# A change to a kernel

A Trainium2 kernel in raw Bass. Each change is traced through the code before it is run; then its result is given, and at the end why.

## The inputs

The reference program's inputs, by name, type and shape:

~~~text
x: float32 [12500, 64]
src: int32 [212500]
dst: int32 [212500]
edge_attr_16: float32 [212500, 16]
L0_gnn_enc_W: float32 [64, 64]
L0_gnn_enc_b: float32 [64]
L0_gnn_msg_W1: float32 [3, 144, 64]
L0_gnn_msg_b1: float32 [3, 64]
L0_gnn_msg_W2: float32 [3, 64, 64]
L0_gnn_msg_b2: float32 [3, 64]
L0_gnn_gru_Wih: float32 [3, 64, 192]
L0_gnn_gru_Whh: float32 [3, 64, 192]
L0_gnn_gru_bih: float32 [3, 192]
L0_gnn_gru_bhh: float32 [3, 192]
L0_gnn_ro_W1: float32 [64, 64]
L0_gnn_ro_b1: float32 [64]
L0_gnn_ro_W2: float32 [64, 64]
L0_gnn_ro_b2: float32 [64]
~~~

## The kernel

This version passes the check below. Parts that the changes do not touch are left out, as marked.

~~~python
import concourse.bass as bass
from concourse import mybir
from contextlib import ExitStack
F32 = mybir.dt.float32
BF16 = mybir.dt.bfloat16
I32 = mybir.dt.int32
U32 = mybir.dt.uint32
ALU = mybir.AluOpType
ACT = mybir.ActivationFunctionType
AX = mybir.AxisListType
LAYERS = 3
HID = 64
EDGE_DIM = 16
NODES = 12500
EDGES = 212500
EDGE_TILES = 8
STEP = EDGE_TILES * 128
STEPS = -(-EDGES // STEP)
WINDOW = 96
FEATS = WINDOW + EDGE_DIM
KEDGE = FEATS + 1
LOOP_STEPS = 8
LOOPS = STEPS // LOOP_STEPS
CHUNK = 468
CPART = CHUNK // 4
CHUNKS = -(-NODES // CHUNK)
LOOPED = CHUNKS - 1
HALF = LOOP_STEPS // 2
NPAD = CHUNKS * CHUNK
NWIN = NPAD + WINDOW
MAX_PASSES = NODES // WINDOW + 1
LAST_PART = (NODES - (CHUNKS - 1) * CHUNK) // 4
GATHER_SLOTS = 4
CREDIT = GATHER_SLOTS
PAIRS = CHUNKS // 2
X_PIECES = [(0, 2), (2, 10), (10, CHUNKS)]
assert CHUNKS == 2 * PAIRS + 1 and LOOPED == LOOPS
GRU_OPS = 6
NORM_OPS = 9
EPS = 1e-5
def build(nc, io):
    with ExitStack() as ctx:
        def sb(name, shape, dt=F32):
            return ctx.enter_context(nc.sbuf_tensor(name, shape, dt))
        def sem(name):
            return ctx.enter_context(nc.semaphore(name))
        p_tab = [nc.dram_tensor(f"p_tab{l}", [NPAD, HID], F32).ap() for l in range(LAYERS)]
        q_tab = [nc.dram_tensor(f"q_tab{l}", [NWIN, HID], F32).ap() for l in range(LAYERS)]
        range_tab = nc.dram_tensor("range_tab", [2, STEPS], F32).ap()
        ident = sb("ident", [128, 128], BF16)
        zeros = sb("zeros", [128, CHUNK])
        iota_i = sb("iota_i", [128, WINDOW], I32)
        stair_i = sb("stair_i", [1, STEPS], I32)
        stair = sb("stair", [1, STEPS])
        rungs_i = sb("rungs_i", [1, MAX_PASSES], I32)
        rungs = sb("rungs", [1, MAX_PASSES])
        enc_w = sb("enc_w", [HID, 2 * HID])
        enc_b = sb("enc_b", [128, 1])
        w1_nodes = sb("w1_nodes", [128, LAYERS, 2 * HID])
        w2t_b2 = sb("w2t_b2", [HID, LAYERS, HID + 1])
        wih = sb("wih", [HID, LAYERS, 3 * HID])
        gate_w = sb("gate_w", [128, LAYERS, 4 * HID])
# ... lines 63 to 73 left out
        rel = sb("rel", [128, STEPS, EDGE_TILES])
# ... lines 75 to 86 left out
        state = sb("state", [128, NWIN])
# ... lines 88 to 93 left out
        pick = [sb(f"pick{s}", [128, STEP]) for s in range(2)]
        source = sb("source", [128, LAYERS, 2, HID])
        pre = [sb(f"pre{s}", [128, EDGE_TILES, HID]) for s in range(2)]
        msg = [sb(f"msg{s}", [128, EDGE_TILES, HID + 1]) for s in range(2)]
        h_enc = [sb(f"h_enc{s}", [128, CHUNK]) for s in range(2)]
        chunk = sb("chunk", [128, CHUNK])
        chunk_deg = sb("chunk_deg", [128, CHUNK])
        zr = sb("zr", [128, CHUNK])
# ... lines 102 to 108 left out
        hid = sb("hid", [HID + 1, CHUNK])
# ... lines 110 to 120 left out
        bank = [ctx.enter_context(nc.psum_tensor(f"bank{i}", [128, 512], F32)) for i in range(5)]
        iota_ps = bank[0][:, 0:WINDOW]
        sum_ps = bank[1]
        zr_ps, n_ps, pq_ps = bank[2], bank[3], bank[4]
        hott_ps = ctx.enter_context(nc.psum_tensor("hott_ps", [128, STEP], BF16))
        pre_ps = [ctx.enter_context(nc.psum_tensor(f"pre_ps{s}", [128, EDGE_TILES, HID], F32)) for s in range(2)]
# ... lines 127 to 129 left out
        weights_in = sem("weights_in")
# ... lines 131 to 136 left out
        zero_rows = sem("zero_rows")
        zeroed = sem("zeroed")
        cleared = sem("cleared")
        sums_clear = sem("sums_clear")
        bias_ready = sem("bias_ready")
        x_in = [sem(f"x_in{q}") for q in range(len(X_PIECES))]
        enc_in = sem("enc_in")
        enc_ps = sem("enc_ps")
        enc_h = sem("enc_h")
        enc_kept = sem("enc_kept")
        enc_projected = sem("enc_projected")
        enc_staged = sem("enc_staged")
        stored = [sem(f"stored{s}") for s in range(2)]
# ... lines 150 to 153 left out
        hot_t_ready = sem("hot_t_ready")
        hot_ready = sem("hot_ready")
        flipped = sem("flipped")
        pick_ready = sem("pick_ready")
        combined = sem("combined")
        added = sem("added")
        msg_ready = sem("msg_ready")
        scattered = sem("scattered")
        summed = sem("summed")
        windows = sem("windows")
        window_step = sem("window_step")
        pass_read = sem("pass_read")
        chunk_in = sem("chunk_in")
        gates_ps = sem("gates_ps")
        zr_ready = sem("zr_ready")
        gru = sem("gru")
        n_ready = sem("n_ready")
# ... lines 171 to 179 left out
        out_done = sem("out_done")
        def done(k):
            return k + (CREDIT + 1)
        def slot_free(k, slots=2):
            return k + (CREDIT + 1 - slots)
        def single_free(k):
            return k + CREDIT
        def arrivals(k, s, each, slots=2):
            return (k - s) * (each // slots) + each
        def cols(c):
            return bass.ds(c * CHUNK, CHUNK)
        def before(l, c):
            return c + l * CHUNKS
# ... lines 193 to 197 left out
        def settle(eng):
            eng.sem_inc(pace, 1)
        def load_flags(eng):
            eng.wait_ge(windows, 1)
            return (eng.value_load(flags[0:1, 0:1], min_val=1, max_val=MAX_PASSES),
                    eng.value_load(flags[0:1, 1:2], min_val=0, max_val=STEPS + MAX_PASSES))
        def run_layer(eng, l, passes, slow, lead=None, front=None, back=None, trail=None, chunk_stage=None, end_pass=None,
                      end_passes=None):
            k0 = 0 if l == 0 else passes * (l * STEPS)
            last = k0 + passes * STEPS - 1
            def part(what, i, k, g, j):
                if what:
                    n = i * LOOP_STEPS + j
                    what(l, n, k + n, g + n, j % GATHER_SLOTS)
            def round_of_steps(i, k, g, with_chunks, first=False, final=False):
                for j in range(LOOP_STEPS):
                    if j + 2 < LOOP_STEPS or not final:
                        part(lead, i, k, g, j + 2)
                    if j + 1 < LOOP_STEPS or not final:
                        part(front, i, k, g, j + 1)
                    if j or not first:
                        part(trail, i, k, g, j - 1)
                    part(back, i, k, g, j)
                    if with_chunks and chunk_stage:
                        if not final:
                            chunk_stage(l, j, i - 1, k + i * LOOP_STEPS - 1)
                        else:
                            half = j // HALF
                            for stage_n in range(2 * (j % HALF), 2 * (j % HALF) + 2):
                                chunk_stage(l, stage_n, i - 1 + half, k + i * LOOP_STEPS + half * HALF - 1)
            def one_pass(k, g, with_chunks):
                part(lead, 0, k, g, 0)
                part(lead, 0, k, g, 1)
                part(front, 0, k, g, 0)
                round_of_steps(0, k, g, False, first=True)
                with eng.Fori(1, LOOPS - 1) as i:
                    round_of_steps(i, k, g, with_chunks)
                round_of_steps(LOOPS - 1, k, g, with_chunks, final=True)
                part(trail, LOOPS - 1, k, g, LOOP_STEPS - 1)
            with eng.If(slow == 0):
                one_pass(k0, l * STEPS, True)
            with eng.Else():
                with eng.Fori(0, passes) as w:
                    one_pass(k0 + w * STEPS, 0, False)
                    if end_pass:
                        end_pass(l, w, k0 + w * STEPS + (STEPS - 1))
                if end_passes:
                    end_passes(l)
                if chunk_stage:
                    with eng.Fori(0, LOOPED) as c:
                        for j in range(LOOP_STEPS):
                            chunk_stage(l, j, c, last)
            if chunk_stage:
                for j in range(LOOP_STEPS):
                    chunk_stage(l, j, LOOPED, last)
        def chunk_rows(table, c):
            rows = table.rearrange("(c p j) f -> c p j f", p=CPART, j=4)
            return rows[bass.ds(c, 1)].rearrange("o p j f -> (o p) j f")
        enc_h_ps = [zr_ps, n_ps]
        enc_pq_ps = [pq_ps, sum_ps]
        def pq_view(ps):
            return ps[0:CPART, :].rearrange("p (j t f) -> p j t f", j=4, t=2)
        block = ctx.enter_context(nc.Block())
        @block.sync
        def _(sp):
            for t in range(2):
                sp.dma_start(enc_w[:, t * HID:(t + 1) * HID], io["enc_W"]).then_inc(enc_in, 16)
            sp.dma_start(enc_b[HID:128, :], io["enc_b"]).then_inc(enc_in, 16)
            sp.dma_start(w1_nodes[HID:128], io["w1_nodes"]).then_inc(enc_in, 16)
            for q, (first, end) in enumerate(X_PIECES):
                piece = slice(first * CHUNK, end * CHUNK)
                sp.dma_start(state[0:HID, piece], io["x_t"][:, piece]).then_inc(x_in[q], 16)
                if q == 0:
                    sp.dma_start(dst_steps, io["dst_steps"]).then_inc(steps_in, 16)
            sp.dma_start(dst_i[:], io["dst"]).then_inc(dst_in, 16)
            def enc_store(c, s):
                sp.wait_ge(enc_staged, done(c))
                settle(sp)
                sp.dma_start(chunk_rows(p_tab[0], c), stage[s][:, 0]).then_inc(stored[s], 16)
                sp.dma_start(chunk_rows(q_tab[0][0:NPAD, :], c), stage[s][:, 1]).then_inc(stored[s], 16)
            with sp.Fori(0, PAIRS) as i:
                for s in range(2):
                    enc_store(i * 2 + s, s)
            enc_store(CHUNKS - 1, 0)
            sp.wait_ge(zeroed, 1)
            for l in range(LAYERS):
                sp.dma_start(q_tab[l][NPAD:NWIN, :], zeros[0:WINDOW, 0:HID]).then_inc(zero_rows, 16)
            passes, slow = load_flags(sp)
            def lead(l, m, k, g, s):
                sp.wait_ge(added, slot_free(k, GATHER_SLOTS))
                settle(sp)
                sp.dma_start(idx[s][:], io["src"][bass.ds(m, 1)].rearrange("o p g -> (o p) g")).then_inc(idx_in[s], 16)
            def front(l, m, k, g, s):
                s = s % 2
                if isinstance(m, int) and m == 0:
                    all_stored(sp, l)
                sp.wait_ge(combined, slot_free(k))
                settle(sp)
                sp.dma_start(pick[s][WINDOW:FEATS, :], io["edge_t"][bass.ds(m, 1)].rearrange("o d e -> (o d) e")).then_inc(edge_in[s], 16)
                base = sp.value_load(base_i[0:1, bass.ds(m, 1)], min_val=0, max_val=NODES)
                sp.dma_start(source[0:WINDOW, l, s, :], q_tab[l][bass.ds(base, WINDOW), :]).then_inc(edge_in[s], 16)
            def end_pass(l, w, k):
                sp.sem_inc(pass_read, 1)
                sp.wait_ge(windows, (passes + 1) * l + w + 2)
                settle(sp)
            def end_passes(l):
                sp.wait_ge(windows, (passes + 1) * (l + 1) + 1)
                settle(sp)
            def chunk_stage(l, j, c, last):
                if l == LAYERS - 1 and j == 2:
                    sp.wait_ge(norm, c * NORM_OPS + 1)
                    settle(sp)
                    sp.dma_start(x_rows[:], chunk_rows(io["x_pad"], c)).then_inc(xr_in, 16)
            sp.wait_ge(cleared, 1)
            sp.wait_ge(zero_rows, 16 * LAYERS)
            for l in range(LAYERS):
                run_layer(sp, l, passes, slow, lead, front, None, None, chunk_stage, end_pass, end_passes)
        @block.gpsimd
        def _(pool):
            nc.gpsimd.memset(ident[:], 1.0).then_inc(consts, 1)
            nc.gpsimd.iota(iota_i[:], pattern=[[1, WINDOW]], base=0, channel_multiplier=0)
            final = (LOOPS - 1) * LOOP_STEPS
            nc.gpsimd.iota(stair_i[:, 0:final], pattern=[[CHUNK, LOOPS - 1], [0, LOOP_STEPS]], base=0, channel_multiplier=0)
            nc.gpsimd.iota(stair_i[:, final:STEPS], pattern=[[CHUNK, 2], [0, HALF]], base=(LOOPS - 1) * CHUNK,
                           channel_multiplier=0)
            nc.gpsimd.iota(rungs_i[:], pattern=[[WINDOW, MAX_PASSES]], base=0, channel_multiplier=0)
            pool.wait_ge(consts, 1)
            nc.gpsimd.affine_select(out=ident[:], in_=ident[:], compare_op=ALU.is_equal, fill=0.0, base=0,
                                    pattern=[[-1, 128]], channel_multiplier=1).then_inc(consts, 1)
            pool.dma_start(w2t_b2[:], io["w2t_b2"]).then_inc(weights_in, 16)
            pool.dma_start(wih[:], io["wih"]).then_inc(weights_in, 16)
            pool.dma_start(bias_zr[:], io["bih"][0:128, :]).then_inc(weights_in, 16)
            pool.dma_start(bias_hzr[:], io["bhh"][0:128, :]).then_inc(weights_in, 16)
            pool.dma_start(bias_in[:], io["bih"][128:192, :]).then_inc(weights_in, 16)
            pool.dma_start(bias_hn[HID:128, :], io["bhh"][128:192, :]).then_inc(weights_in, 16)
            pool.wait_ge(reduced, 1)
            with nc.allow_non_contiguous_dma(reason="two numbers for each partition, once"):
                for k in range(2):
                    pool.dma_start(range_tab[k:k + 1, :].rearrange("o (p j) -> (o p) j", j=2),
                                   low_high[:, k, :]).then_inc(range_out, 16)
            pool.dma_start(ro_w1[HID:128, :], io["ro_W1"]).then_inc(weights_in, 16)
            pool.dma_start(ro_b1[:], io["ro_b1"]).then_inc(weights_in, 16)
            pool.wait_ge(range_out, 32)
            pool.dma_start(base_all[:], range_tab[0:1, :].to_broadcast([128, STEPS])).then_inc(range_in, 16)
            pool.dma_start(base_f[:], range_tab[0:1, :]).then_inc(range_in, 16)
            pool.dma_start(high_f[:], range_tab[1:2, :]).then_inc(range_in, 16)
            pool.dma_start(ro_w2b[:], io["ro_w2b"]).then_inc(weights_in, 16)
            for s in range(2):
                pool.dma_start(source[WINDOW:KEDGE, :, s, :], io["w1_edge"]).then_inc(weights_in, 16)
            pool.wait_ge(setup, 1)
            pool.dma_start(gate_w[HID:128, :, 0:2 * HID], io["whh"][:, :, 0:2 * HID]).then_inc(weights_in, 16)
            pool.dma_start(gate_w[HID:128, :, 3 * HID:4 * HID], io["whh"][:, :, 2 * HID:3 * HID]).then_inc(weights_in, 16)
            pool.wait_ge(consts, 2)
            nc.gpsimd.memset(state[0:HID, NPAD:NWIN], 0.0).then_inc(sums_clear, 1)
            pool.wait_ge(sums_clear, 1)
            nc.gpsimd.memset(degree[HID:HID + 1, :], 0.0).then_inc(sums_clear, 1)
            passes, slow = load_flags(pool)
            def lead(l, m, k, g, s):
                pool.wait_ge(idx_in[s], arrivals(k, s, 16, GATHER_SLOTS))
                pool.wait_ge(added, slot_free(k, GATHER_SLOTS))
                settle(pool)
                for g in range(EDGE_TILES):
                    pool.indirect_dma_start(
                        out=p_src[s][:, g, :], out_offset=None, in_=p_tab[l],
                        in_offset=bass.IndirectOffsetOnAxis(ap=idx[s][:, g:g + 1], axis=0)).then_inc(gathered[s], 16)
            def end_pass(l, w, k):
                pool.wait_ge(added, done(k))
                settle(pool)
                pool.inc_swdge_sem(gathered, [16 * EDGE_TILES * STEPS // GATHER_SLOTS] * GATHER_SLOTS, mode="sub")
                pool.sem_inc(pass_read, 1)
            for l in range(LAYERS):
                all_stored(pool, l)
                run_layer(pool, l, passes, slow, lead, end_pass=end_pass)
        @block.tensor
        def _(pe):
            pe.sem_inc(enc_ps, CREDIT)
            pe.sem_inc(enc_projected, CREDIT)
            pe.sem_inc(flipped, CREDIT)
            pe.sem_inc(combined, CREDIT)
            pe.sem_inc(scattered, CREDIT)
            pe.sem_inc(projected, 1)
            pe.sem_inc(hid_ps, 1)
            def enc_hidden(c, s):
                pe.wait_ge(enc_h, slot_free(c))
                settle(pe)
                nc.tensor.matmul(enc_h_ps[s][:, 0:CHUNK], enc_w[:], state[0:HID, cols(c)], start=True, stop=True).then_inc(enc_ps, 1)
            def enc_project(c, s):
                pe.wait_ge(enc_h, done(c))
                pe.wait_ge(enc_staged, slot_free(c))
                hn = h_enc[s][:].rearrange("q (p j) -> q j p", j=4)
                for j in range(4):
                    last = nc.tensor.matmul(enc_pq_ps[s][0:CPART, j * 128:(j + 1) * 128], hn[HID:128, j, :],
                                            w1_nodes[HID:128, 0, :], start=True, stop=True)
                last.then_inc(enc_projected, 1)
            pe.wait_ge(enc_in, 64)
            for q, (first, end) in enumerate(X_PIECES):
                pe.wait_ge(x_in[q], 16)
                if q == 0:
                    enc_hidden(0, 0)
                    enc_hidden(1, 1)
                else:
                    with pe.Fori(first // 2, end // 2) as i:
                        for s in range(2):
                            enc_project(i * 2 + (s - 2), s)
                            enc_hidden(i * 2 + s, s)
            enc_project(CHUNKS - 3, 0)
            enc_hidden(CHUNKS - 1, 0)
            enc_project(CHUNKS - 2, 1)
            enc_project(CHUNKS - 1, 0)
            pe.wait_ge(weights_in, 16 * 13)
            for l in range(LAYERS):
                pe.wait_ge(enc_h, done(CHUNKS - 1))
                if l:
                    pe.wait_ge(vw_sb, l)
                nc.tensor.matmul(zr_ps[0:HID + 1, 0:3 * HID], w2t_b2[:, l, :], wih[:, l, :], start=True, stop=True).then_inc(vw_ps, 1)
            pe.wait_ge(vw_sb, LAYERS)
            pe.wait_ge(cleared, 1)
            pe.wait_ge(consts, 2)
            pe.wait_ge(enc_staged, done(CHUNKS - 1))
            passes, slow = load_flags(pe)
            def lead(l, m, k, g, s):
                s = s % 2
                pe.wait_ge(hot_t_ready, done(k))
                pe.wait_ge(pick_ready, single_free(k))
                for g in range(EDGE_TILES):
                    last = nc.tensor.transpose(hott_ps[0:WINDOW, g * 128:(g + 1) * 128], hot_t[s][:, g, :], ident[:])
                last.then_inc(flipped, 1)
            def front(l, m, k, g, s):
                s = s % 2
                pe.wait_ge(pick_ready, done(k))
                pe.wait_ge(edge_in[s], arrivals(k, s, 32))
                pe.wait_ge(added, slot_free(k))
                for g in range(EDGE_TILES):
                    last = nc.tensor.matmul(pre_ps[s][:, g, :], pick[s][0:KEDGE, g * 128:(g + 1) * 128],
                                            source[0:KEDGE, l, s, :], start=True, stop=True)
                last.then_inc(combined, 1)
            def back(l, m, k, g, s):
                s = s % 2
                pe.wait_ge(hot_ready, done(k))
                pe.wait_ge(msg_ready, done(k))
                pe.wait_ge(summed, single_free(k))
                for g in range(EDGE_TILES):
                    last = nc.tensor.matmul(sum_ps[0:HID + 1, 0:WINDOW], msg[s][:, g, :], hot[s][:, g, :],
                                            start=(g == 0), stop=(g == EDGE_TILES - 1))
                last.then_inc(scattered, 1)
            def chunk_stage(l, j, c, last):
                n = before(l, c)
                if j == 0:
                    pe.wait_ge(chunk_in, n + 1)
                    if l == LAYERS - 1:
                        pe.wait_ge(hid_ready, c + 1)
                    for ps, g in ((zr_ps, 0), (n_ps, 2 * HID)):
                        nc.tensor.matmul(ps[:, 0:CHUNK], gate_w[:, l, g:g + 128], chunk[:], start=True, stop=False)
                        end = nc.tensor.matmul(ps[:, 0:CHUNK], deg_w[HID:HID + 1, l, g:g + 128],
                                               chunk_deg[HID:HID + 1, :], start=False, stop=True)
                    end.then_inc(gates_ps, 1)
                if j == 3:
                    pe.wait_ge(gru, GRU_OPS * (n + 1) + 1)
                    if l < LAYERS - 1:
                        pe.wait_ge(staged, n + 1)
                        hn = h_next[:].rearrange("q (p j) -> q j p", j=4)
                        for q in range(4):
                            end = nc.tensor.matmul(pq_ps[0:CPART, q * 128:(q + 1) * 128], hn[HID:128, q, :],
                                                   w1_nodes[HID:128, l + 1, :], start=True, stop=True)
                        end.then_inc(projected, 1)
                    else:
                        settle(pe)
                        nc.tensor.matmul(zr_ps[0:HID, 0:CHUNK], ro_w1[HID:128, :], h_next[HID:128, :],
                                         start=True, stop=True).then_inc(hid_ps, 1)
                if j == 4 and l == LAYERS - 1:
                    pe.wait_ge(hid_ready, c + 2)
                    pe.wait_ge(norm, c * NORM_OPS + 1)
                    hv = hid[:].rearrange("q (p j) -> q j p", j=4)
                    for q in range(4):
                        end = nc.tensor.matmul(pq_ps[0:CPART, q * HID:(q + 1) * HID], hv[:, q, :], ro_w2b[:],
                                               start=True, stop=True)
                    end.then_inc(y_ps, 1)
            for l in range(LAYERS):
                if l == LAYERS - 1:
                    pe.wait_ge(staged, CHUNKS * l + 1)
                run_layer(pe, l, passes, slow, lead, front, back, None, chunk_stage)
        @block.scalar
        def _(act):
            for credit in (enc_kept, enc_staged):
                act.sem_inc(credit, CREDIT)
            def enc_chunk(c, s, n_stored):
                act.wait_ge(enc_h, done(c))
                nc.scalar.copy(state[HID:128, cols(c)], h_enc[s][HID:128, :]).then_inc(enc_kept, 1)
                act.wait_ge(enc_projected, done(c))
                if n_stored is not None:
                    act.wait_ge(stored[s], n_stored)
                nc.scalar.copy(stage[s][:].rearrange("p t j f -> p j t f"), pq_view(enc_pq_ps[s])).then_inc(enc_staged, 1)
            for c in range(2):
                enc_chunk(c, c, None)
# ... lines 492 to 496 left out
            for l in range(LAYERS):
                act.wait_ge(vw_ps, l + 1)
                nc.scalar.copy(gate_w[0:HID, l, 0:3 * HID], zr_ps[0:HID, 0:3 * HID])
                nc.scalar.copy(deg_w[HID:HID + 1, l, 0:3 * HID], zr_ps[HID:HID + 1, 0:3 * HID]).then_inc(vw_sb, 1)
            passes, slow = load_flags(act)
            act.wait_ge(cleared, 1)
            act.wait_ge(bias_ready, 1)
            for credit in (pick_ready, msg_ready):
                act.sem_inc(credit, CREDIT)
            for credit in (staged, h_kept, hid_ready):
                act.sem_inc(credit, 1)
            act.sem_inc(out_done, 16)
            act.wait_ge(enc_kept, done(CHUNKS - 1))
            def lead(l, m, k, g, s):
                s = s % 2
                act.wait_ge(flipped, done(k))
                act.wait_ge(combined, slot_free(k))
                nc.scalar.copy(pick[s][0:WINDOW, :], hott_ps[0:WINDOW, :]).then_inc(pick_ready, 1)
            def back(l, m, k, g, s):
                s = s % 2
                act.wait_ge(added, done(k))
                act.wait_ge(scattered, slot_free(k))
                nc.scalar.activation(msg[s][:, :, 0:HID], pre[s][:], ACT.Relu).then_inc(msg_ready, 1)
            def chunk_stage(l, j, c, last):
                n = before(l, c)
                if j == 0:
                    act.wait_ge(summed, done(last))
                    act.wait_ge(gru, n * GRU_OPS + 1)
                    if l:
                        act.wait_ge(h_kept, CHUNKS * l + 1)
                    nc.scalar.copy(chunk[:], state[:, cols(c)])
                    nc.scalar.copy(chunk_deg[HID:HID + 1, :], degree[HID:HID + 1, cols(c)]).then_inc(chunk_in, 1)
                if j == 1:
                    act.wait_ge(gates_ps, n + 1)
                    nc.scalar.activation(zr[:], zr_ps[:, 0:CHUNK], ACT.Sigmoid, bias=bias_zr[:, l:l + 1]).then_inc(zr_ready, 1)
                if j == 2:
                    act.wait_ge(gru, GRU_OPS * n + 4)
                    nc.scalar.activation(n_hi[HID:128, :], npre[:], ACT.Tanh, bias=bias_in[:, l:l + 1]).then_inc(n_ready, 1)
                if j == 3 and l < LAYERS - 1:
                    act.wait_ge(gru, GRU_OPS * (n + 1) + 1)
                    nc.scalar.copy(state[HID:128, cols(c)], h_next[HID:128, :]).then_inc(h_kept, 1)
                if j == 4 and l < LAYERS - 1:
                    act.wait_ge(projected, n + 2)
                    act.wait_ge(stored[0], stored_before(l, c))
                    nc.scalar.copy(stage[0][:].rearrange("p t j f -> p j t f"), pq_view(pq_ps)).then_inc(staged, 1)
                    act.wait_ge(staged, n + 2)
                    act.dma_start(chunk_rows(p_tab[l + 1], c), stage[0][:, 0]).then_inc(stored[0], 16)
                    act.dma_start(chunk_rows(q_tab[l + 1][0:NPAD, :], c), stage[0][:, 1]).then_inc(stored[0], 16)
                if j == 4 and l == LAYERS - 1:
                    act.wait_ge(hid_ps, c + 2)
                    act.wait_ge(norm, c * NORM_OPS + 1)
                    nc.scalar.activation(hid[0:HID, :], zr_ps[0:HID, 0:CHUNK], ACT.Relu, bias=ro_b1[:]).then_inc(hid_ready, 1)
                if j == 6 and l == LAYERS - 1:
                    act.wait_ge(norm, c * NORM_OPS + 8)
                    nc.scalar.activation(sd[:], veps[:], ACT.Sqrt).then_inc(sd_ready, 1)
                if j == 7 and l == LAYERS - 1:
                    act.wait_ge(norm, (c + 1) * NORM_OPS + 1)
                    if isinstance(c, int) and c == CHUNKS - 1:
                        act.dma_start(io["out"][c * CHUNK:NODES, :].rearrange("(p j) f -> p j f", j=4),
                                      y_out[0:LAST_PART]).then_inc(out_done, 16)
                    else:
                        act.dma_start(chunk_rows(io["out"][0:(CHUNKS - 1) * CHUNK, :], c), y_out[:]).then_inc(out_done, 16)
            for l in range(LAYERS):
                run_layer(act, l, passes, slow, lead, None, back, None, chunk_stage)
            act.wait_ge(out_done, 16 * (CHUNKS + 1))
        @block.vector
        def _(dve):
            for credit in (enc_h, hot_t_ready, hot_ready, added, summed):
                dve.sem_inc(credit, CREDIT)
            dve.sem_inc(gru, 1)
            dve.sem_inc(norm, 1)
            nc.vector.memset(zeros[:], 0.0).then_inc(zeroed, 1)
            nc.vector.memset(gate_w[:], 0.0)
            nc.vector.memset(deg_w[:], 0.0).then_inc(setup, 1)
            dve.wait_ge(enc_in, 64)
            dve.wait_ge(zeroed, 1)
            def enc_chunk(c, s):
                dve.wait_ge(enc_ps, done(c))
                dve.wait_ge(enc_kept, slot_free(c))
                dve.wait_ge(enc_projected, slot_free(c))
                nc.vector.tensor_scalar(h_enc[s][HID:128, :], enc_h_ps[s][HID:128, 0:CHUNK], enc_b[HID:128, :],
                                        None, ALU.add).then_inc(enc_h, 1)
                nc.vector.tensor_copy(state[0:HID, cols(c)], zeros[0:HID, :]).then_inc(sums_clear, 1)
            for c in range(2):
                enc_chunk(c, c)
            dve.wait_ge(steps_in, 16)
            nc.vector.tensor_reduce(low_high[:, 0, :], dst_steps, AX.X, ALU.min)
            nc.vector.tensor_reduce(low_high[:, 1, :], dst_steps, AX.X, ALU.max).then_inc(reduced, 1)
            with dve.Fori(1, 5) as i:
                for s in range(2):
                    enc_chunk(i * 2 + s, s)
            chain = [1]
            def link(op):
                chain[0] += 1
                op.then_inc(setup, 1)
                dve.wait_ge(setup, chain[0])
# ... lines 593 to 606 left out
            link(nc.vector.scalar_tensor_tensor(slow_f[:], passes_f[:], -1.0, late_n[:], ALU.add, ALU.add))
            nc.vector.tensor_copy(flags[0:1, 0:1], passes_f[:])
            nc.vector.tensor_copy(flags[0:1, 1:2], slow_f[:]).then_inc(windows, 1)
            with dve.Fori(5, PAIRS) as i:
                for s in range(2):
                    enc_chunk(i * 2 + s, s)
            enc_chunk(CHUNKS - 1, 0)
            nc.vector.tensor_tensor(rel[:], dst_i[:], base_all[:].unsqueeze(2).to_broadcast([128, STEPS, EDGE_TILES]), ALU.subtract)
            nc.vector.memset(hid[HID:HID + 1, :], 1.0)
            for s in range(2):
                nc.vector.memset(pick[s][WINDOW:128, :], 1.0)
                last = nc.vector.memset(msg[s][:], 1.0)
            last.then_inc(cleared, 1)
            dve.wait_ge(weights_in, 16 * 13)
            nc.vector.tensor_tensor(bias_zr[:], bias_zr[:], bias_hzr[:], ALU.add).then_inc(bias_ready, 1)
            dve.wait_ge(sums_clear, 2 + CHUNKS)
            dve.wait_ge(cleared, 1)
            passes, slow = load_flags(dve)
            def rel_of(m):
                return rel[:, bass.ds(m, 1), :].rearrange("p o g -> p (o g)").unsqueeze(2).to_broadcast([128, EDGE_TILES, WINDOW])
            node = iota_ps.unsqueeze(1).to_broadcast([128, EDGE_TILES, WINDOW])
            def lead(l, m, k, g, s):
                s = s % 2
                dve.wait_ge(flipped, slot_free(k))
                nc.vector.tensor_tensor(hot_t[s][:], rel_of(m), node, ALU.is_equal).then_inc(hot_t_ready, 1)
            def front(l, m, k, g, s):
                s = s % 2
                dve.wait_ge(scattered, slot_free(k))
                nc.vector.tensor_tensor(hot[s][:], rel_of(m), node, ALU.is_equal).then_inc(hot_ready, 1)
            def back(l, m, k, g, s):
                r, s = s, s % 2
                dve.wait_ge(gathered[r], arrivals(g, r, 16 * EDGE_TILES, GATHER_SLOTS))
                dve.wait_ge(combined, done(k))
                dve.wait_ge(msg_ready, slot_free(k))
                nc.vector.tensor_tensor(pre[s][:], pre_ps[s][:], p_src[r][:], ALU.add).then_inc(added, 1)
            def trail(l, m, k, g, s):
                base = dve.value_load(base_i[0:1, bass.ds(m, 1)], min_val=0, max_val=NODES)
                dve.wait_ge(scattered, done(k))
                dve.wait_ge(summed, single_free(k))
                here = bass.ds(base, WINDOW)
                nc.vector.tensor_tensor(state[0:HID, here], sum_ps[0:HID, 0:WINDOW], state[0:HID, here], ALU.add)
                nc.vector.tensor_tensor(degree[HID:HID + 1, here], sum_ps[HID:HID + 1, 0:WINDOW],
                                        degree[HID:HID + 1, here], ALU.add).then_inc(summed, 1)
            def end_pass(l, w, k):
                dve.wait_ge(hot_ready, done(k))
                dve.wait_ge(pass_read, (passes * l + w + 1) * 2)
                nc.vector.tensor_scalar(rel[:], rel[:], float(-WINDOW), None, ALU.add)
                nc.vector.tensor_scalar(start_f[:], start_f[:], float(WINDOW), None, ALU.add).then_inc(window_step, 1)
                dve.wait_ge(window_step, (passes + 1) * l + w + 1)
                nc.vector.tensor_scalar(base_i[:], start_f[:], float(NODES), None, ALU.min).then_inc(windows, 1)
                dve.wait_ge(windows, (passes + 1) * l + w + 2)
                settle(dve)
            def end_passes(l):
                nc.vector.tensor_tensor(rel[:], dst_i[:], base_all[:].unsqueeze(2).to_broadcast([128, STEPS, EDGE_TILES]), ALU.subtract)
                nc.vector.tensor_copy(start_f[:], base_f[:]).then_inc(window_step, 1)
                nc.vector.tensor_scalar(base_i[:], base_f[:], float(NODES), None, ALU.min).then_inc(windows, 1)
                dve.wait_ge(windows, (passes + 1) * (l + 1) + 1)
                settle(dve)
            def chunk_stage(l, j, c, last):
                n = before(l, c)
                g0 = GRU_OPS * n + 1
                if j == 1:
                    dve.wait_ge(chunk_in, n + 1)
                    dve.wait_ge(summed, done(last))
                    nc.vector.tensor_copy(state[0:HID, cols(c)], zeros[0:HID, :])
                    nc.vector.tensor_copy(degree[HID:HID + 1, cols(c)], zeros[HID:HID + 1, :]).then_inc(gru, 1)
                    dve.wait_ge(zr_ready, n + 1)
                    nc.vector.scalar_tensor_tensor(rn[:], n_ps[HID:128, 0:CHUNK], bias_hn[HID:128, l:l + 1], zr[HID:128, :],
                                                   ALU.add, ALU.mult).then_inc(gru, 1)
                    dve.wait_ge(gru, g0 + 2)
                    nc.vector.tensor_tensor(npre[:], n_ps[0:HID, 0:CHUNK], rn[:], ALU.add).then_inc(gru, 1)
                if j == 2:
                    dve.wait_ge(n_ready, n + 1)
                    nc.vector.tensor_tensor(diff[:], chunk[HID:128, :], n_hi[HID:128, :], ALU.subtract).then_inc(gru, 1)
                    dve.wait_ge(gru, g0 + 4)
                    nc.vector.tensor_tensor(zdiff[HID:128, :], zr[0:HID, :], diff[:], ALU.mult).then_inc(gru, 1)
                    dve.wait_ge(gru, g0 + 5)
                    if l < LAYERS - 1:
                        dve.wait_ge(projected, n + 1)
                        dve.wait_ge(h_kept, n + 1)
                    else:
                        dve.wait_ge(hid_ps, c + 1)
                    nc.vector.tensor_tensor(h_next[HID:128, :], n_hi[HID:128, :], zdiff[HID:128, :], ALU.add).then_inc(gru, 1)
                if j == 5 and l == LAYERS - 1:
                    n0 = c * NORM_OPS + 1
                    dve.wait_ge(y_ps, c + 1)
                    dve.wait_ge(xr_in, c * 16 + 16)
                    nc.vector.tensor_tensor(y[:], pq_ps[0:CPART, 0:4 * HID].rearrange("p (j f) -> p j f", j=4), x_rows[:], ALU.add).then_inc(norm, 1)
                    dve.wait_ge(norm, n0 + 1)
                    nc.vector.tensor_reduce(ysum[:], y[:], AX.X, ALU.add).then_inc(norm, 1)
                    dve.wait_ge(norm, n0 + 2)
                    nc.vector.tensor_scalar(ymean[:], ysum[:], 1.0 / HID, None, ALU.mult).then_inc(norm, 1)
                    dve.wait_ge(norm, n0 + 3)
                    nc.vector.tensor_tensor(yc[:], y[:], ymean[:].unsqueeze(2).to_broadcast([CPART, 4, HID]), ALU.subtract).then_inc(norm, 1)
                    dve.wait_ge(norm, n0 + 4)
                    nc.vector.tensor_tensor(ysq[:], yc[:], yc[:], ALU.mult).then_inc(norm, 1)
                    dve.wait_ge(norm, n0 + 5)
                    nc.vector.tensor_reduce(vsum[:], ysq[:], AX.X, ALU.add).then_inc(norm, 1)
                    dve.wait_ge(norm, n0 + 6)
                    nc.vector.tensor_scalar(veps[:], vsum[:], 1.0 / HID, EPS, ALU.mult, ALU.add).then_inc(norm, 1)
                if j == 6 and l == LAYERS - 1:
                    n0 = c * NORM_OPS + 1
                    dve.wait_ge(sd_ready, c + 1)
                    nc.vector.reciprocal(rstd[:], sd[:]).then_inc(norm, 1)
                    dve.wait_ge(norm, n0 + 8)
                    dve.wait_ge(out_done, c * 16 + 16)
                    nc.vector.tensor_tensor(y_out[:], yc[:], rstd[:].unsqueeze(2).to_broadcast([CPART, 4, HID]), ALU.mult).then_inc(norm, 1)
# ... lines 714 to 717 left out
def kernel(**inputs):
# ... lines 719 to 734 left out
    arrays = {
# ... lines 736 to 739 left out
        "dst_steps": dst.reshape(STEPS // 2, 2, STEP),
        "edge_t": edge.reshape(STEPS, STEP, EDGE_DIM).transpose(0, 2, 1),
        "enc_W": a["enc_W"],
        "enc_b": a["enc_b"][:, None],
        "w1_nodes": np.concatenate([w1[:, :HID], w1[:, HID:2 * HID]], 2).transpose(1, 0, 2),
        "w1_edge": np.concatenate([w1[:, 2 * HID:], a["msg_b1"][:, None]], 1).transpose(1, 0, 2),
        "w2t_b2": np.concatenate([a["msg_W2"], a["msg_b2"][:, None]], 1).transpose(2, 0, 1),
# ... lines 747 to 755 left out
    io = {}
    for name, v in arrays.items():
# ... lines 758 to 761 left out
        io[name] = nc.dram_tensor(f"in_{name}", v.shape, dt, kind="ExternalInput").ap()
    io["out"] = nc.dram_tensor("out", (NODES, HID), F32, kind="ExternalOutput").ap()
# ... lines 764 to 767 left out
~~~

## The check

Each version is built for the chip and then run in the instruction-level simulator with its race detector on. The run must end, and the outputs must be finite and agree with the reference within bounds. A version can fail by a data race, a semaphore race, a deadlock, NaN or inf, wrong values, a read of memory that it has not written, or a refusal by the build. The simulator fills memory that was never written with NaN and refuses most reads of bytes that still belong to an earlier tile.

## Change 1, to the kernel above

~~~diff
--- before.py
+++ after.py
@@ -34,6 +34,8 @@
 CREDIT = GATHER_SLOTS
 PAIRS = CHUNKS // 2
 X_PIECES = [(0, 2), (2, 10), (10, CHUNKS)]
+SETUP_PAIR = 8
+ONES = 5
 assert CHUNKS == 2 * PAIRS + 1 and LOOPED == LOOPS
 GRU_OPS = 6
 NORM_OPS = 9
@@ -54,8 +56,10 @@
         stair = sb("stair", [1, STEPS])
         rungs_i = sb("rungs_i", [1, MAX_PASSES], I32)
         rungs = sb("rungs", [1, MAX_PASSES])
-        enc_w = sb("enc_w", [HID, 2 * HID])
+        enc_w = sb("enc_w", [128, HID])
         enc_b = sb("enc_b", [128, 1])
+        enc_wt_b = sb("enc_wt_b", [128, HID + 1])
+        enc_w1 = sb("enc_w1", [HID + 1, 2 * HID])
         w1_nodes = sb("w1_nodes", [128, LAYERS, 2 * HID])
         w2t_b2 = sb("w2t_b2", [HID, LAYERS, HID + 1])
         wih = sb("wih", [HID, LAYERS, 3 * HID])
@@ -95,7 +99,7 @@
         source = sb("source", [128, LAYERS, 2, HID])
         pre = [sb(f"pre{s}", [128, EDGE_TILES, HID]) for s in range(2)]
         msg = [sb(f"msg{s}", [128, EDGE_TILES, HID + 1]) for s in range(2)]
-        h_enc = [sb(f"h_enc{s}", [128, CHUNK]) for s in range(2)]
+        x_one = [sb(f"x_one{s}", [HID + 1, CHUNK]) for s in range(2)]
         chunk = sb("chunk", [128, CHUNK])
         chunk_deg = sb("chunk_deg", [128, CHUNK])
         zr = sb("zr", [128, CHUNK])
@@ -139,11 +143,11 @@
         cleared = sem("cleared")
         sums_clear = sem("sums_clear")
         bias_ready = sem("bias_ready")
+        enc_in = sem("enc_in")
         x_in = [sem(f"x_in{q}") for q in range(len(X_PIECES))]
-        enc_in = sem("enc_in")
-        enc_ps = sem("enc_ps")
-        enc_h = sem("enc_h")
-        enc_kept = sem("enc_kept")
+        w1_ps = sem("w1_ps")
+        w1_sb = sem("w1_sb")
+        enc_x = sem("enc_x")
         enc_projected = sem("enc_projected")
         enc_staged = sem("enc_staged")
         stored = [sem(f"stored{s}") for s in range(2)]
@@ -164,6 +168,8 @@
         window_step = sem("window_step")
         pass_read = sem("pass_read")
         chunk_in = sem("chunk_in")
+        enc_ps = sem("enc_ps")
+        enc_h = sem("enc_h")
         gates_ps = sem("gates_ps")
         zr_ready = sem("zr_ready")
         gru = sem("gru")
@@ -253,23 +259,23 @@
         def chunk_rows(table, c):
             rows = table.rearrange("(c p j) f -> c p j f", p=CPART, j=4)
             return rows[bass.ds(c, 1)].rearrange("o p j f -> (o p) j f")
-        enc_h_ps = [zr_ps, n_ps]
         enc_pq_ps = [pq_ps, sum_ps]
         def pq_view(ps):
             return ps[0:CPART, :].rearrange("p (j t f) -> p j t f", j=4, t=2)
         block = ctx.enter_context(nc.Block())
         @block.sync
         def _(sp):
-            for t in range(2):
-                sp.dma_start(enc_w[:, t * HID:(t + 1) * HID], io["enc_W"]).then_inc(enc_in, 16)
-            sp.dma_start(enc_b[HID:128, :], io["enc_b"]).then_inc(enc_in, 16)
+            sp.dma_start(enc_wt_b[HID:128, :], io["enc_wt_b"]).then_inc(enc_in, 16)
             sp.dma_start(w1_nodes[HID:128], io["w1_nodes"]).then_inc(enc_in, 16)
             for q, (first, end) in enumerate(X_PIECES):
                 piece = slice(first * CHUNK, end * CHUNK)
-                sp.dma_start(state[0:HID, piece], io["x_t"][:, piece]).then_inc(x_in[q], 16)
+                sp.dma_start(state[HID:128, piece], io["x_t"][:, piece]).then_inc(x_in[q], 16)
                 if q == 0:
                     sp.dma_start(dst_steps, io["dst_steps"]).then_inc(steps_in, 16)
             sp.dma_start(dst_i[:], io["dst"]).then_inc(dst_in, 16)
+            sp.wait_ge(zeroed, 1)
+            for l in range(LAYERS):
+                sp.dma_start(q_tab[l][NPAD:NWIN, :], zeros[0:WINDOW, 0:HID]).then_inc(zero_rows, 16)
             def enc_store(c, s):
                 sp.wait_ge(enc_staged, done(c))
                 settle(sp)
@@ -279,9 +285,6 @@
                 for s in range(2):
                     enc_store(i * 2 + s, s)
             enc_store(CHUNKS - 1, 0)
-            sp.wait_ge(zeroed, 1)
-            for l in range(LAYERS):
-                sp.dma_start(q_tab[l][NPAD:NWIN, :], zeros[0:WINDOW, 0:HID]).then_inc(zero_rows, 16)
             passes, slow = load_flags(sp)
             def lead(l, m, k, g, s):
                 sp.wait_ge(added, slot_free(k, GATHER_SLOTS))
@@ -308,7 +311,7 @@
                     sp.wait_ge(norm, c * NORM_OPS + 1)
                     settle(sp)
                     sp.dma_start(x_rows[:], chunk_rows(io["x_pad"], c)).then_inc(xr_in, 16)
-            sp.wait_ge(cleared, 1)
+            sp.wait_ge(cleared, ONES)
             sp.wait_ge(zero_rows, 16 * LAYERS)
             for l in range(LAYERS):
                 run_layer(sp, l, passes, slow, lead, front, None, None, chunk_stage, end_pass, end_passes)
@@ -324,6 +327,8 @@
             pool.wait_ge(consts, 1)
             nc.gpsimd.affine_select(out=ident[:], in_=ident[:], compare_op=ALU.is_equal, fill=0.0, base=0,
                                     pattern=[[-1, 128]], channel_multiplier=1).then_inc(consts, 1)
+            pool.dma_start(enc_w[HID:128, :], io["enc_W"]).then_inc(weights_in, 16)
+            pool.dma_start(enc_b[HID:128, :], io["enc_b"]).then_inc(weights_in, 16)
             pool.dma_start(w2t_b2[:], io["w2t_b2"]).then_inc(weights_in, 16)
             pool.dma_start(wih[:], io["wih"]).then_inc(weights_in, 16)
             pool.dma_start(bias_zr[:], io["bih"][0:128, :]).then_inc(weights_in, 16)
@@ -348,7 +353,13 @@
             pool.dma_start(gate_w[HID:128, :, 0:2 * HID], io["whh"][:, :, 0:2 * HID]).then_inc(weights_in, 16)
             pool.dma_start(gate_w[HID:128, :, 3 * HID:4 * HID], io["whh"][:, :, 2 * HID:3 * HID]).then_inc(weights_in, 16)
             pool.wait_ge(consts, 2)
-            nc.gpsimd.memset(state[0:HID, NPAD:NWIN], 0.0).then_inc(sums_clear, 1)
+            ones = (pick[0][WINDOW:128, :], msg[0][:], pick[1][WINDOW:128, :], msg[1][:], hid[HID:HID + 1, :])
+            for n, rows in enumerate(ones):
+                if n:
+                    pool.wait_ge(cleared, n)
+                nc.gpsimd.memset(rows, 1.0).then_inc(cleared, 1)
+            pool.wait_ge(cleared, ONES)
+            nc.gpsimd.memset(state[0:HID, :], 0.0).then_inc(sums_clear, 1)
             pool.wait_ge(sums_clear, 1)
             nc.gpsimd.memset(degree[HID:HID + 1, :], 0.0).then_inc(sums_clear, 1)
             passes, slow = load_flags(pool)
@@ -370,48 +381,35 @@
                 run_layer(pool, l, passes, slow, lead, end_pass=end_pass)
         @block.tensor
         def _(pe):
-            pe.sem_inc(enc_ps, CREDIT)
             pe.sem_inc(enc_projected, CREDIT)
             pe.sem_inc(flipped, CREDIT)
             pe.sem_inc(combined, CREDIT)
             pe.sem_inc(scattered, CREDIT)
             pe.sem_inc(projected, 1)
             pe.sem_inc(hid_ps, 1)
-            def enc_hidden(c, s):
-                pe.wait_ge(enc_h, slot_free(c))
-                settle(pe)
-                nc.tensor.matmul(enc_h_ps[s][:, 0:CHUNK], enc_w[:], state[0:HID, cols(c)], start=True, stop=True).then_inc(enc_ps, 1)
+            pe.wait_ge(enc_in, 32)
+            nc.tensor.matmul(zr_ps[0:HID + 1, 0:2 * HID], enc_wt_b[HID:128, :], w1_nodes[HID:128, 0, :],
+                             start=True, stop=True).then_inc(w1_ps, 1)
+            pe.wait_ge(w1_sb, 1)
             def enc_project(c, s):
-                pe.wait_ge(enc_h, done(c))
+                pe.wait_ge(enc_x, done(c))
                 pe.wait_ge(enc_staged, slot_free(c))
-                hn = h_enc[s][:].rearrange("q (p j) -> q j p", j=4)
+                xv = x_one[s][:].rearrange("q (p j) -> q j p", j=4)
                 for j in range(4):
-                    last = nc.tensor.matmul(enc_pq_ps[s][0:CPART, j * 128:(j + 1) * 128], hn[HID:128, j, :],
-                                            w1_nodes[HID:128, 0, :], start=True, stop=True)
+                    last = nc.tensor.matmul(enc_pq_ps[s][0:CPART, j * 128:(j + 1) * 128], xv[:, j, :],
+                                            enc_w1[:], start=True, stop=True)
                 last.then_inc(enc_projected, 1)
-            pe.wait_ge(enc_in, 64)
-            for q, (first, end) in enumerate(X_PIECES):
-                pe.wait_ge(x_in[q], 16)
-                if q == 0:
-                    enc_hidden(0, 0)
-                    enc_hidden(1, 1)
-                else:
-                    with pe.Fori(first // 2, end // 2) as i:
-                        for s in range(2):
-                            enc_project(i * 2 + (s - 2), s)
-                            enc_hidden(i * 2 + s, s)
-            enc_project(CHUNKS - 3, 0)
-            enc_hidden(CHUNKS - 1, 0)
-            enc_project(CHUNKS - 2, 1)
+            with pe.Fori(0, PAIRS) as i:
+                for s in range(2):
+                    enc_project(i * 2 + s, s)
             enc_project(CHUNKS - 1, 0)
-            pe.wait_ge(weights_in, 16 * 13)
+            pe.wait_ge(weights_in, 16 * 15)
             for l in range(LAYERS):
-                pe.wait_ge(enc_h, done(CHUNKS - 1))
                 if l:
                     pe.wait_ge(vw_sb, l)
                 nc.tensor.matmul(zr_ps[0:HID + 1, 0:3 * HID], w2t_b2[:, l, :], wih[:, l, :], start=True, stop=True).then_inc(vw_ps, 1)
             pe.wait_ge(vw_sb, LAYERS)
-            pe.wait_ge(cleared, 1)
+            pe.wait_ge(cleared, ONES)
             pe.wait_ge(consts, 2)
             pe.wait_ge(enc_staged, done(CHUNKS - 1))
             passes, slow = load_flags(pe)
@@ -446,6 +444,11 @@
                     pe.wait_ge(chunk_in, n + 1)
                     if l == LAYERS - 1:
                         pe.wait_ge(hid_ready, c + 1)
+                    if l == 0:
+                        settle(pe)
+                        nc.tensor.matmul(n_ps[HID:128, 0:CHUNK], enc_w[HID:128, :], chunk[HID:128, :],
+                                         start=True, stop=True).then_inc(enc_ps, 1)
+                        pe.wait_ge(enc_h, c + 1)
                     for ps, g in ((zr_ps, 0), (n_ps, 2 * HID)):
                         nc.tensor.matmul(ps[:, 0:CHUNK], gate_w[:, l, g:g + 128], chunk[:], start=True, stop=False)
                         end = nc.tensor.matmul(ps[:, 0:CHUNK], deg_w[HID:HID + 1, l, g:g + 128],
@@ -478,11 +481,10 @@
                 run_layer(pe, l, passes, slow, lead, front, back, None, chunk_stage)
         @block.scalar
         def _(act):
-            for credit in (enc_kept, enc_staged):
-                act.sem_inc(credit, CREDIT)
+            act.sem_inc(enc_staged, CREDIT)
+            act.wait_ge(w1_ps, 1)
+            nc.scalar.copy(enc_w1[:], zr_ps[0:HID + 1, 0:2 * HID]).then_inc(w1_sb, 1)
             def enc_chunk(c, s, n_stored):
-                act.wait_ge(enc_h, done(c))
-                nc.scalar.copy(state[HID:128, cols(c)], h_enc[s][HID:128, :]).then_inc(enc_kept, 1)
                 act.wait_ge(enc_projected, done(c))
                 if n_stored is not None:
                     act.wait_ge(stored[s], n_stored)
@@ -499,14 +501,13 @@
                 nc.scalar.copy(gate_w[0:HID, l, 0:3 * HID], zr_ps[0:HID, 0:3 * HID])
                 nc.scalar.copy(deg_w[HID:HID + 1, l, 0:3 * HID], zr_ps[HID:HID + 1, 0:3 * HID]).then_inc(vw_sb, 1)
             passes, slow = load_flags(act)
-            act.wait_ge(cleared, 1)
+            act.wait_ge(cleared, ONES)
             act.wait_ge(bias_ready, 1)
             for credit in (pick_ready, msg_ready):
                 act.sem_inc(credit, CREDIT)
             for credit in (staged, h_kept, hid_ready):
                 act.sem_inc(credit, 1)
             act.sem_inc(out_done, 16)
-            act.wait_ge(enc_kept, done(CHUNKS - 1))
             def lead(l, m, k, g, s):
                 s = s % 2
                 act.wait_ge(flipped, done(k))
@@ -561,28 +562,32 @@
             act.wait_ge(out_done, 16 * (CHUNKS + 1))
         @block.vector
         def _(dve):
-            for credit in (enc_h, hot_t_ready, hot_ready, added, summed):
+            for credit in (enc_x, hot_t_ready, hot_ready, added, summed):
                 dve.sem_inc(credit, CREDIT)
             dve.sem_inc(gru, 1)
             dve.sem_inc(norm, 1)
             nc.vector.memset(zeros[:], 0.0).then_inc(zeroed, 1)
+            for s in range(2):
+                last = nc.vector.memset(x_one[s][HID:HID + 1, :], 1.0)
             nc.vector.memset(gate_w[:], 0.0)
             nc.vector.memset(deg_w[:], 0.0).then_inc(setup, 1)
-            dve.wait_ge(enc_in, 64)
-            dve.wait_ge(zeroed, 1)
             def enc_chunk(c, s):
-                dve.wait_ge(enc_ps, done(c))
-                dve.wait_ge(enc_kept, slot_free(c))
                 dve.wait_ge(enc_projected, slot_free(c))
-                nc.vector.tensor_scalar(h_enc[s][HID:128, :], enc_h_ps[s][HID:128, 0:CHUNK], enc_b[HID:128, :],
-                                        None, ALU.add).then_inc(enc_h, 1)
-                nc.vector.tensor_copy(state[0:HID, cols(c)], zeros[0:HID, :]).then_inc(sums_clear, 1)
-            for c in range(2):
-                enc_chunk(c, c)
+                nc.vector.tensor_copy(x_one[s][0:HID, :], state[HID:128, cols(c)]).then_inc(enc_x, 1)
+            dve.wait_ge(x_in[0], 16)
+            enc_chunk(0, 0)
+            enc_chunk(1, 1)
             dve.wait_ge(steps_in, 16)
             nc.vector.tensor_reduce(low_high[:, 0, :], dst_steps, AX.X, ALU.min)
+            dve.wait_ge(x_in[1], 16)
+            enc_chunk(2, 0)
+            enc_chunk(3, 1)
             nc.vector.tensor_reduce(low_high[:, 1, :], dst_steps, AX.X, ALU.max).then_inc(reduced, 1)
-            with dve.Fori(1, 5) as i:
+            with dve.Fori(2, X_PIECES[1][1] // 2) as i:
+                for s in range(2):
+                    enc_chunk(i * 2 + s, s)
+            dve.wait_ge(x_in[2], 16)
+            with dve.Fori(X_PIECES[1][1] // 2, SETUP_PAIR) as i:
                 for s in range(2):
                     enc_chunk(i * 2 + s, s)
             chain = [1]
@@ -607,20 +612,15 @@
             link(nc.vector.scalar_tensor_tensor(slow_f[:], passes_f[:], -1.0, late_n[:], ALU.add, ALU.add))
             nc.vector.tensor_copy(flags[0:1, 0:1], passes_f[:])
             nc.vector.tensor_copy(flags[0:1, 1:2], slow_f[:]).then_inc(windows, 1)
-            with dve.Fori(5, PAIRS) as i:
+            with dve.Fori(SETUP_PAIR, PAIRS) as i:
                 for s in range(2):
                     enc_chunk(i * 2 + s, s)
             enc_chunk(CHUNKS - 1, 0)
             nc.vector.tensor_tensor(rel[:], dst_i[:], base_all[:].unsqueeze(2).to_broadcast([128, STEPS, EDGE_TILES]), ALU.subtract)
-            nc.vector.memset(hid[HID:HID + 1, :], 1.0)
-            for s in range(2):
-                nc.vector.memset(pick[s][WINDOW:128, :], 1.0)
-                last = nc.vector.memset(msg[s][:], 1.0)
-            last.then_inc(cleared, 1)
-            dve.wait_ge(weights_in, 16 * 13)
+            dve.wait_ge(weights_in, 16 * 15)
             nc.vector.tensor_tensor(bias_zr[:], bias_zr[:], bias_hzr[:], ALU.add).then_inc(bias_ready, 1)
-            dve.wait_ge(sums_clear, 2 + CHUNKS)
-            dve.wait_ge(cleared, 1)
+            dve.wait_ge(sums_clear, 2)
+            dve.wait_ge(bias_ready, 1)
             passes, slow = load_flags(dve)
             def rel_of(m):
                 return rel[:, bass.ds(m, 1), :].rearrange("p o g -> p (o g)").unsqueeze(2).to_broadcast([128, EDGE_TILES, WINDOW])
@@ -665,6 +665,10 @@
             def chunk_stage(l, j, c, last):
                 n = before(l, c)
                 g0 = GRU_OPS * n + 1
+                if j == 0 and l == 0:
+                    dve.wait_ge(enc_ps, c + 1)
+                    nc.vector.tensor_scalar(chunk[HID:128, :], n_ps[HID:128, 0:CHUNK], enc_b[HID:128, :], None,
+                                            ALU.add).then_inc(enc_h, 1)
                 if j == 1:
                     dve.wait_ge(chunk_in, n + 1)
                     dve.wait_ge(summed, done(last))
@@ -740,6 +744,7 @@
         "dst_steps": dst.reshape(STEPS // 2, 2, STEP),
         "edge_t": edge.reshape(STEPS, STEP, EDGE_DIM).transpose(0, 2, 1),
         "enc_W": a["enc_W"],
+        "enc_wt_b": np.concatenate([a["enc_W"].T, a["enc_b"][:, None]], 1),
         "enc_b": a["enc_b"][:, None],
         "w1_nodes": np.concatenate([w1[:, :HID], w1[:, HID:2 * HID]], 2).transpose(1, 0, 2),
         "w1_edge": np.concatenate([w1[:, 2 * HID:], a["msg_b1"][:, None]], 1).transpose(1, 0, 2),
~~~

### Trace

1. The hunks, in order.
- Constants `SETUP_PAIR = 8` and `ONES = 5`.
- SBUF: `enc_w` becomes [128, HID]; `enc_wt_b` and `enc_w1` are new; `h_enc` gives way to `x_one` [65, 468] twice.
- Semaphores: `enc_kept` goes; `w1_ps`, `w1_sb`, `enc_x` come; `enc_ps` and `enc_h` move.
- `enc_h_ps` goes.
- Sync: x lands in `state[HID:128]`; `enc_in` gets two DMAs; the `zero_rows` DMAs move up; `cleared` is awaited at 5.
- GpSimd: two more `weights_in` DMAs; five memsets of 1.0; a memset of all of `state[0:HID]`.
- Tensor: a product into `zr_ps`, `enc_project` from `x_one`, and an encoder matmul into `n_ps` in chunk stage 0 of layer 0.
- Scalar: copies `enc_w1`; the `enc_kept` copy and waits go.
- Vector: fills `x_one`; its memsets of ones and zero copies go; it adds `enc_b` into `chunk`.
- Host: `enc_wt_b`.

2. Space. Per partition, `enc_w` falls from 512 to 256 bytes, `enc_wt_b` adds 260 and `enc_w1` adds 512; `x_one` costs what `h_enc` cost (1872 bytes each). Net growth is 516 bytes. Allocation lines are left out, so no total can be formed. PSUM is unchanged, and semaphores grow by two.

3. Algebra. Is `enc_w1` the right matrix? The stationary operand is `enc_wt_b[HID:128, :]`, whose row o holds enc_W[i, o] for 64 i, then enc_b[o]. The product with `w1_nodes[HID:128, 0, :]` has row i = sum over o of W[i,o]·w1[o,:], and row 64 = b·w1. With the 1.0 in row 64 of `x_one`, the projection equals (xW+b)·w1. K is 65 on both operands, and the output is 117 × 128 per j, four times 128 fp32 = one bank. Values agree up to fp32 rounding.

4. Who writes `x_one` before the read? Row 64 comes from `nc.vector.memset(x_one[s][HID:HID + 1, :], 1.0)`, which has no increment. Rows 0..63 come from `tensor_copy(x_one[s][0:HID, :], ...).then_inc(enc_x, 1)`, later on the same engine. PE waits `enc_x`. The Trainium skill states that the VectorE queue is strict FIFO and that the next op waits for the pipe to empty, so an increment of the later copy implies the memset has ended. The memset and copy touch disjoint rows.

5. Setup slots. `enc_x`, `enc_projected` and `enc_staged` each start at 4. Chunk 0: the copy waits `enc_projected` ≥ 3, passes, `enc_x` becomes 5, PE waits `done(0)` = 5. Chunk 1 waits 4. Chunk 2 waits 5, which is the projection of chunk 0, the last reader of slot 0. Chunk 26 waits 29, chunk 24's projection. ACT increments `enc_staged` as before; its loop is partly left out.

6. Does every x read follow its DMA? Chunks 0, 1 after `x_in[0]`; chunks 2, 3 and `Fori(2, 5)` = 4..9 after `x_in[1]`, whose piece is 2..9; `Fori(5, 8)` = 10..15, `Fori(8, 13)` = 16..25 and 26 after `x_in[2]`. All 27 are covered once.

7. Weight counts. GpSimd's old list is w2t_b2, wih, four biases, ro_w1, ro_b1, ro_w2b, two `source`, two `gate_w` = 13; with `enc_w` and `enc_b` it is 15. PE and DVE both wait `16 * 15`, so PE's read of `enc_w` and DVE's of `enc_b` follow their DMAs. `enc_in` now has two DMAs and PE waits 32.

8. Setup circularity. Could an early wait close a cycle? SP's `wait_ge(zeroed, 1)` needs only DVE's first memset, and `dst_steps` is issued ahead of it. PE needs `w1_sb`, ACT needs `w1_ps`, and PE needs only `enc_in` for that. DVE's first reduction needs `steps_in`; between the two reductions chunks 2 and 3 need projections of 0 and 1, which need nothing from GpSimd. `reduced` then releases GpSimd, and `setup` was incremented earlier. No cycle in the printed lines.

9. Ones and zeros. GpSimd's memsets raise `cleared` to 1..5, each after a wait on the one before. SP, PE and ACT wait 5 before they touch `pick`, `msg` or `hid`; DVE touches none of them, so dropping its wait is harmless. Start partitions are 96, 0 and 64. `state[0:HID, :]` covers all NWIN columns, and `sums_clear` reaches 2 after `degree`; DVE waits 2 before `trail`. The x DMA owns partitions 64..127, disjoint from that memset.
The removed `dve.wait_ge(zeroed, 1)` leaves DVE's later reads of `zeros` in chunk stage 1. SP waits `zeroed` before the `edge_in` DMAs, PE waits `edge_in` before `combined`, and DVE waits `combined` in `back`. That chain orders them.

10. Bank `zr_ps`. The w1 product is read by ACT, which raises `w1_sb`; PE waits it before anything else. The `vw` products follow. The dropped `enc_h` wait guarded `zr_ps` and `n_ps` readers that no longer exist. `n_ps` is unused in setup.

11. Chunk stage 0, layer 0, c = 0. ACT copies `state[:, cols(0)]` into `chunk`, with x in 64..127, and raises `chunk_in` to 1. PE waits 1, writes `n_ps[HID:128, 0:468]` and raises `enc_ps` to 1. DVE waits `c + 1` = 1, writes `chunk[HID:128]` and raises `enc_h` to 1. PE waits 1, then runs the gate matmuls. Neither semaphore has a credit any more: both `sem_inc` lines went, so c + 1 is exact through c = 26 (27).
ACT's read of x follows DVE's `x_in` waits through `summed`. DVE's overwrite of `chunk` follows PE's read through `enc_ps`. PE's second write of `n_ps` follows DVE's read through `enc_h`, so there is no bank collision. DVE's read of `chunk` in `diff` follows through `gates_ps`, `zr_ready` and `n_ready`.

12. Reuse at c = 1. The new matmul overwrites `n_ps`, last read by `rn` and `npre` of chunk 0. PE waited `gru` ≥ GRU_OPS·1 + 1 = 7 in stage 3, after all six. ACT's rewrite of `chunk` waits `gru` ≥ 7 too, and PE's gate reads precede that through `gates_ps`. ACT's store of h_next into `state[HID:128, cols(c)]` follows the read of x there.

13. Is the encoder matmul legal? K = 64 from partition 64 for both operands, M = 64 into partitions 64..127, 468 fp32 in one bank. The Trainium skill has the row tile follow the operands' start partition and the column tile the output's, at 0/32/64/96; this is tile (64, 64). The earlier form doubled `enc_W` to reach those partitions, so this is a new operand shape, but it fits. The later `start=True` over all 128 partitions clears the bits again.

14. Can DVE's new block at stage 0 stop the ring? In round i, step 0, DVE has already run lead 2, front 1, trail of the previous step, and back 0. PE needs `hot_t_ready` for 2, `pick_ready` for 1, `hot_ready` and `msg_ready` for 0; ACT needs `flipped` 2, `combined` 0, `added` 0 and `summed` of `last`. All are supplied without DVE going further. In the final round, step 4 starts c = 25 with `last` = k + 203, and trail 3 has just run. Stages 0 and 1 come in that order on every engine. The tail chunk 26 and the slow path run the same order after all steps. Each closes.

15. Left out: `all_stored`, ACT's setup loop, the DVE chain lines and the host padding; none is guessed at. The riskiest new access is DVE's in-place rewrite of `chunk[HID:128]` between two PE reads, closed by `enc_ps` before it and `pe.wait_ge(enc_h, c + 1)` after it. What risk remains is a builder objection to the (64, 64) matmul, or a hidden line. The forecast is a pass.

Verdict before the run: it passes the check (chance of passing: 85 in 100).

### Result

The version passed the check.

## Why change 1 passed

A near version failed with a data race:

~~~text
RaceCondition: Single-core race (core 0)
READ(rel) without proper synchronization with prior op WRITE(rel) which is DVE instruction #49, but this READ is only synchronized with DVE instructions through #46.
Prior Instruction I-17731 : DVE TensorTensor out=[dt.float32@rel_set:[[1664, 128], [1, 1664]]] in=[dt.int32@dst_i_set:[[1664, 128], [1, 1664]], dt.float32@base_all_set:[[208, 128], [1, 208], [0, 8]]] op=AluOpType.subtract 
[cut]
~~~

From that version to this one:

~~~diff
--- before.py
+++ after.py
@@ -621,4 +621,5 @@
             nc.vector.tensor_tensor(bias_zr[:], bias_zr[:], bias_hzr[:], ALU.add).then_inc(bias_ready, 1)
             dve.wait_ge(sums_clear, 2)
+            dve.wait_ge(bias_ready, 1)
             passes, slow = load_flags(dve)
             def rel_of(m):
~~~

The easiest place to break is DVE's read of `rel`. `nc.vector.tensor_tensor(rel[:], dst_i[:], ...)` has no increment. `lead` and `front` read it on the same engine through `rel_of(m)`.

In the kernel before the change, DVE's own memsets of ones followed that write, the last with `last.then_inc(cleared, 1)`. `dve.wait_ge(cleared, 1)` therefore also covered `rel`. The change moves those memsets to GpSimd, so `cleared` no longer covers the `rel` write. In its place stands `dve.wait_ge(bias_ready, 1)`: the `bias_zr` add comes after the `rel` write on DVE and raises `bias_ready`, so waiting for it covers the write.

The near version lacks only that wait. Its message names the `rel` subtract as DVE instruction #49, while the READ is synchronized only through #46. The reader is not printed; likely it is the first `is_equal` in `lead`.

The deciding rule comes from the message and the Trainium skill's VectorE page: on DVE, a same-engine read after a write needs a wait or an explicit drain. That page also says one intervening DVE op removed the stale read it measured, and the `bias_zr` add is such an op here; the near version on a chip is not run.

The trace in hindsight. The forecast was right, but the deciding risk was never tested: no step looks at the read of `rel`.

Step 9 is false in "so dropping its wait is harmless": that wait also ordered the `rel` write, and only the new `dve.wait_ge(bias_ready, 1)` replaces it. The trace never mentions that line.

Step 4 overstates "the next op waits for the pipe to empty": the Trainium skill adds that an op that is not held starts earlier.

The other counts recompute, among them 516 bytes, 29 for chunk 26, 15 weight DMAs and 7 for `gru`.

The result settles for the simulator the doubt over the (64, 64) matmul. Step 15 left hidden lines open without guessing.

To carry over. When work moves to another engine and takes its semaphore along, list every earlier write on the old engine that a wait on that semaphore also covered. Then find the wait that now orders each of them before its same-engine reader.
